# A change to a kernel

A Trainium2 kernel in raw Bass. Each change is traced through the code before it is run; then its result is given, and at the end why.

## The inputs

From the reference program:

~~~python
kernel_name = 'mk_decoder_preln_d2_seqx_r8_0bd736'
~~~

The reference program's inputs, by name, type and shape:

~~~text
x: float32 [16, 256, 128]
ctx_512: float32 [16, 64, 64]
L0_attn_in_proj_w: float32 [512, 128]
L0_attn_conv_w: float32 [256, 1, 4]
L0_attn_conv_b: float32 [256]
L0_attn_x_proj_w: float32 [40, 256]
L0_attn_dt_proj_w: float32 [256, 8]
L0_attn_dt_proj_b: float32 [256]
L0_attn_A_log: float32 [256, 16]
L0_attn_D: float32 [256]
L0_attn_out_proj_w: float32 [128, 256]
L0_attn_gate_w: float32 [8, 128]
L0_attn_w1: float32 [8, 512, 128]
L0_attn_w2: float32 [8, 128, 512]
L0_xattn_Wk: float32 [128, 128]
L0_xattn_bk: float32 [128]
L0_xattn_Wq: float32 [128, 128]
L0_xattn_bq: float32 [128]
L0_xattn_Wv: float32 [128, 128]
L0_xattn_bv: float32 [128]
L0_xattn_Wck: float32 [64, 128]
L0_xattn_bck: float32 [128]
L0_xattn_Wcq: float32 [128, 128]
L0_xattn_bcq: float32 [128]
L0_xattn_Wcv: float32 [64, 128]
L0_xattn_bcv: float32 [128]
L0_xattn_Wp: float32 [128, 128]
L0_xattn_bp: float32 [128]
L0_ffn_clip_x: float32 [1]
L0_ffn_clip_down: float32 [1]
L0_ffn_w_gate: float32 [352, 128]
L0_ffn_w_up: float32 [352, 128]
L0_ffn_w_down: float32 [128, 352]
L1_attn_w_in: float32 [128, 128]
L1_attn_w_out: float32 [128, 128]
L1_attn_w_gate: float32 [128, 128]
L1_attn_b_gate: float32 [128]
L1_attn_log_decay: float32 [64]
L1_attn_frequency: float32 [64]
L1_attn_coupling: float32 [4, 16, 16]
L1_attn_w_mlp1: float32 [512, 128]
L1_attn_b_mlp1: float32 [512]
L1_attn_w_mlp2: float32 [128, 512]
L1_attn_b_mlp2: float32 [128]
L1_attn_ln1_g: float32 [128]
L1_attn_ln1_b: float32 [128]
L1_attn_ln2_g: float32 [128]
L1_attn_ln2_b: float32 [128]
L1_xattn_ln1_g: float32 [128]
L1_xattn_ln1_b: float32 [128]
L1_xattn_ln2_g: float32 [128]
L1_xattn_ln2_b: float32 [128]
L1_xattn_a1_wq: float32 [16, 128, 32]
L1_xattn_a1_wk: float32 [16, 128, 32]
L1_xattn_a1_wv: float32 [16, 128, 32]
L1_xattn_a1_li1_w: float32 [512, 128]
L1_xattn_a1_li1_b: float32 [128]
L1_xattn_a1_lnx_g: float32 [128]
L1_xattn_a1_lnx_b: float32 [128]
L1_xattn_a1_lny_g: float32 [128]
L1_xattn_a1_lny_b: float32 [128]
L1_xattn_a1_ln3_g: float32 [128]
L1_xattn_a1_ln3_b: float32 [128]
L1_xattn_a1_li2_w: float32 [128, 512]
L1_xattn_a1_li2_b: float32 [512]
L1_xattn_a1_li3_w: float32 [512, 128]
L1_xattn_a1_li3_b: float32 [128]
L1_xattn_a2_wq: float32 [16, 128, 32]
L1_xattn_a2_wk: float32 [16, 64, 32]
L1_xattn_a2_wv: float32 [16, 64, 32]
L1_xattn_a2_li1_w: float32 [512, 128]
L1_xattn_a2_li1_b: float32 [128]
L1_xattn_a2_lnx_g: float32 [128]
L1_xattn_a2_lnx_b: float32 [128]
L1_xattn_a2_lny_g: float32 [64]
L1_xattn_a2_lny_b: float32 [64]
L1_xattn_a2_ln3_g: float32 [128]
L1_xattn_a2_ln3_b: float32 [128]
L1_xattn_a2_li2_w: float32 [128, 512]
L1_xattn_a2_li2_b: float32 [512]
L1_xattn_a2_li3_w: float32 [512, 128]
L1_xattn_a2_li3_b: float32 [128]
L1_ffn_Wr: float32 [8, 128]
L1_ffn_W1: float32 [8, 512, 128]
L1_ffn_W2: float32 [8, 128, 256]
~~~

## The kernel

This version passes the check below. Parts that the changes do not touch are left out, as marked.

~~~python
import itertools
import math
from contextlib import ExitStack
import concourse.bass as bass
from concourse import mybir
F32 = mybir.dt.float32
BF16 = mybir.dt.bfloat16
I32 = mybir.dt.int32
U32 = mybir.dt.uint32
ACT = mybir.ActivationFunctionType
ALU = mybir.AluOpType
AX_X = mybir.AxisListType.X
P = 128
NB, L = 16, 256
NT = NB * L // P
TB = L // P
C = 128
# ... lines 18 to 21 left out
def wait(eng, sem, value):
    if isinstance(value, int) and value <= 0:
        return
    eng.wait_ge(sem, value)
# ... lines 26 to 33 left out
class Steps:
# ... lines 35 to 38 left out
    def begin(self, turn):
        if isinstance(turn, int):
            if self.origin is None:
                self.base += self.n
            else:
                assert self.n == self.per_turn or self.n == 0, (self.n, self.per_turn)
                self.base = self.origin + turn * self.per_turn if not isinstance(self.turn, int) else self.base + self.n
            self.peeled = turn + 1
        else:
            if self.origin is None:
# ... lines 49 to 84 left out
class Norm:
# ... lines 86 to 105 left out
    def stats(self, nc, ve, st, turn, src):
        if isinstance(turn, int) and turn == 0:
# ... lines 108 to 152 left out
class Routed:
# ... lines 154 to 162 left out
    def send(self, nc, xs, i):
        for k, row in enumerate((self.first[:, i, :], self.second[:, i % self.ring, :])):
            nc.gpsimd.indirect_dma_start(xs, bass.IndirectOffsetOnAxis(self.idx[:, k, i:i + 1], 0), row, None).then_inc(self.sent, 16)
def mamba(nc, xres, rt, ident, dram, mtag, store):
    NS, GN = 16, 4
    NG = NS // GN
    TAPS = 4
    SP = 3 * NG
    E, T = 8, 8
    LUMPS = NT // T
# ... lines 173 to 175 left out
    xs, _, filled = store
    first12, second, map_row, map_own, idx = rt.first, rt.second, rt.map_row, rt.map_own, rt.idx
    with ExitStack() as ctx:
# ... lines 179 to 187 left out
        alog = sc.sb("alog", [P, 2, NS])
        aneg = sc.sb("aneg", [P, 2, NS])
# ... lines 190 to 216 left out
        decay = [sc.sb(f"decay{c}", [P, NS, L]) for c in range(2)]
        state = [sc.sb(f"state{s}", [P, 2, NS, L]) for s in range(2)]
# ... lines 219 to 226 left out
        before = sc.sb("before", [P, P])
# ... lines 228 to 233 left out
        both = sc.sb("both", [P, T, E])
# ... lines 235 to 254 left out
        rturnP = endsP[:, 0, :]
# ... lines 256 to 258 left out
        names = ("weights", "zeroed", "selected", "setup", "step", "h_ready", "xn_ready", "rr_ready", "turned",
# ... lines 260 to 262 left out
                 "out_ready", "oss_ready", "orr_ready", "x2_ready", "kept", "means", "shifts", "grown", "kept_part",
                 "consts", "rturned", "rowT_ready", "logits", "lgs_ready", "doubled", "chosen", "split", "shared", "ranked", "slotted",
                 "run_ready", "counted", "route_step")
        S = {n: sc.sem(n) for n in names}
        block = ctx.enter_context(nc.Block())
        def rows(buf, t):
            return buf[:, TB * t:TB * t + TB, :] if isinstance(t, int) else buf[:, bass.ds(t * TB, TB), :]
        def row(buf, t, g):
            i = t * TB + g
            return buf[:, i, :] if isinstance(i, int) else buf[:, bass.ds(i, 1), :]
        def row2(buf, t, g):
            i = t * TB + g
            return buf[:, i, :] if isinstance(i, int) else buf[:, bass.ds(i, 1), :].rearrange("p a c -> p (a c)")
        def batches(eng):
            for j in turns(eng, NB // 2, last=7):
                for s in range(2):
                    yield 2 * j + s, s, not (isinstance(j, int) and j == NB // 2 - 1 and s == 1)
        def routed(t):
            return (t - 6) // 4 if isinstance(t, int) and t in (6, 10, 14) else None
# ... lines 282 to 292 left out
        def _(pool):
# ... lines 294 to 308 left out
            def front(t):
                pool.wait_ge(S["means"], 2 * t + 2)
                wait(pool, S["xn_ready"], t)
                nc.gpsimd.tensor_tensor(norm.rstd[:], norm.var[:], norm.power[:], ALU.pow).then_inc(norm.rstd_ready, 1)
                pool.wait_ge(norm.rstd_ready, t + 1)
                rstd = norm.rstd[:, :, 0]
                nc.gpsimd.tensor_tensor(shift[:], nmean[:], rstd, ALU.mult).then_inc(S["shifts"], 1)
                st.do(nc.gpsimd.tensor_tensor(ss[:], norm.stat[:, :, 7], rstd, ALU.mult))
                st.do(nc.gpsimd.tensor_tensor(ss[:], ss[:], rstd, ALU.mult))
                st.done(nc.gpsimd.tensor_tensor(rr[:], ss[:], norm.power[:, :, 0], ALU.pow))
                st.hold(spare)
                nc.gpsimd.tensor_scalar(rr[:], rr[:], 1e12 * math.sqrt(C), None, ALU.min).then_inc(S["rr_ready"], 1)
            def split(t, s):
                pool.wait_ge(S["bc_copied"], t + 1)
                pool.wait_ge(S["high_ready"], t + 1)
                wait(pool, S["bc_ready"], (t - 1) * SP)
                st.done(nc.gpsimd.tensor_tensor(bcr[:], bc[:], bc3[s][0:32, :], ALU.subtract))
                st.hold(spare)
                st.done(nc.gpsimd.tensor_copy(bc3[s][32:64, :], bcr[:]))
                st.hold(spare)
                st.do(nc.gpsimd.tensor_copy(bcm[:], bcr[:]))
                nc.gpsimd.tensor_tensor(bc3[s][64:96, :], bcr[:], bcm[:], ALU.subtract).then_inc(S["bc3_ready"], 1)
                pool.wait_ge(S["bc3_ready"], t + 1)
                st.hold(spare)
            def lost_part(t):
                pool.wait_ge(S["kept_part"], 2 * t + 2)
                st.do(nc.gpsimd.tensor_tensor(lost[:], em[:], part[:], ALU.subtract))
                nc.gpsimd.tensor_tensor(pos[:], pos[:], lost[:], ALU.add).then_inc(S["pos_ready"], 1)
            def root_out(t):
                pool.wait_ge(S["oss_ready"], t + 1)
                wait(pool, S["x2_ready"], t)
                st.done(nc.gpsimd.tensor_tensor(orr[:], oss[:], norm.power[:, :, 0], ALU.pow))
                st.hold(spare)
                nc.gpsimd.tensor_scalar(orr[:], orr[:], 1e12, math.sqrt(C), ALU.min, ALU.mult).then_inc(S["orr_ready"], 1)
            front(0)
            split(0, 0)
            lost_part(0)
            exact = dict(allow_small_or_imprecise_dtypes=True)
            pool.iota(col[:], pattern=[[0, T], [1, E]], base=0, channel_multiplier=0, **exact).then_inc(S["consts"], 1)
            pool.iota(first12[:, :, C], pattern=[[1, NT]], base=0, channel_multiplier=NT, **exact).then_inc(S["consts"], 1)
            pool.iota(turn_w[:], pattern=[[0, E], [XW, CAP // XW]], base=0, channel_multiplier=0, **exact).then_inc(S["consts"], 1)
            pool.iota(tile_no[:], pattern=[[1, J], [0, E]], base=0, channel_multiplier=0, **exact).then_inc(S["consts"], 1)
            pool.memset(ones[:], 1.0).then_inc(S["consts"], 1)
            pool.memset(run[:], 0.0).then_inc(S["consts"], 1)
            pool.memset(before[:], 0.0).then_inc(S["consts"], 1)
            pool.wait_ge(S["consts"], 7)
            pool.affine_select(out=before[:], in_=before[:], compare_op=ALU.is_ge, fill=1.0, base=0,
                               pattern=[[-1, P]], channel_multiplier=1).then_inc(S["consts"], 1)
            pool.wait_ge(S["consts"], 8)
            pool.wait_ge(filled, 32 * BLANKS)
            def sets(lump, lo, hi):
                pool.wait_ge(S["doubled"], 2 * lump + 2)
                pool.wait_ge(S["shared"], 2 * lump + 2)
                pool.wait_ge(S["slotted"], lump + 1)
                for i in range(lump * T + lo, lump * T + hi):
# ... lines 364 to 380 stand in the diff
            nc.scalar.activation(aneg[:], alog[:], ACT.Exp).then_inc(S["setup"], 1)
            def norm_in(t):
                ac.wait_ge(S["shifts"], t + 1)
                wait(ac, S["grown"], t)
                for g in range(TB):
                    ins = nc.scalar.activation(h[:, g, :], row2(xres, t, g), ACT.Identity, bias=shift[:, g:g + 1],
                                               scale=norm.rstd[:, g, :])
                ins.then_inc(S["h_ready"], 1)
            def unit(t, s):
                ac.wait_ge(S["rr_ready"], t + 1)
                ac.wait_ge(S["h_ready"], t + 1)
                wait(ac, S["turned"], t - 1)
                wait(ac, S["kept"], t - 1)
                for g in range(TB):
                    ins = nc.scalar.activation(xn[s][:, g, :], h[:, g, :], ACT.Copy, scale=rr[:, g:g + 1])
                ins.then_inc(S["xn_ready"], 1)
            def size_out(t):
                ac.wait_ge(S["out_ready"], t + 1)
                wait(ac, S["orr_ready"], t)
                for g in range(TB):
                    ins = nc.scalar.activation(osq[:, g, :], outP[:, g, :], ACT.Square, accum_out=oss[:, g:g + 1])
                ins.then_inc(S["oss_ready"], 1)
            def store(t):
                ac.wait_ge(S["orr_ready"], t + 1)
# ... lines 405 to 415 stand in the diff
                mine = first12[:, lump * T:lump * T + T, :]
                wait(ac, rt.sent, 16 * 2 * T * lump)
                nc.scalar.activation(second[:, :, 0:C], mine[..., 0:C], ACT.Copy).then_inc(S["doubled"], 1)
                nc.scalar.activation(second[:, :, C], mine[..., C], ACT.Copy, bias=float(CAP)).then_inc(S["doubled"], 1)
                ac.wait_ge(S["split"], lump + 1)
                for k in range(2):
                    nc.scalar.activation(first12[:, lump * T:lump * T + T, C + 1] if k == 0 else second[:, :, C + 1], apart[:], ACT.Sigmoid, scale=1.0 - 2.0 * k
                                         ).then_inc(S["shared"], 1)
            def turn_in(t):
                ac.wait_ge(S["turned"], t + 1)
                wait(ac, S["projected"], 2 * t)
                nc.scalar.activation(xnT[:, TAPS - 1:], turnP, ACT.Copy).then_inc(S["xnT_ready"], 1)
            def front(t, s, done):
                ac.wait_ge(S["projected"], 2 * t + 1)
                wait(ac, S["yT_ready"], t - 1)
                for c in range(2):
                    ins = nc.scalar.activation(u[s][:, c, :], xmP[:, c, :], ACT.Silu, bias=convb[:, c:c + 1])
                ins.then_inc(S["u_ready"], 1)
                if done is not None:
                    size_out(done)
                ac.wait_ge(S["projected"], 2 * t + 2)
                nc.scalar.activation(sres[s][:], resP[:], ACT.Silu).then_inc(S["sres_ready"], 1)
                ac.wait_ge(S["dbl_ready"], t + 1)
                nc.scalar.activation(dtT[:], dblP[0:8, 1, :], ACT.Copy).then_inc(S["dt_copied"], 1)
                wait(ac, S["bc3_ready"], t)
                wait(ac, S["bc_ready"], (t - 1) * SP)
                nc.scalar.activation(bc3[s][0:32, :], dblP[0:32, 0, :], ACT.Copy).then_inc(S["high_ready"], 1)
                nc.scalar.activation(bc[:], dblP[0:32, 0, :], ACT.Copy).then_inc(S["bc_copied"], 1)
            def soft(t):
                ac.wait_ge(S["pre_ready"], t + 1)
                wait(ac, S["delta_ready"], t)
                wait(ac, S["pos_ready"], t)
                for c in range(2):
                    nc.scalar.activation(pos[:, c, :], xmP[:, c, :], ACT.Relu, bias=dtb[:, c:c + 1]
                                         ).then_inc(S["mag_ready"], 1)
                    nc.scalar.activation(mag[:, c, :], xmP[:, c, :], ACT.Abs, bias=dtb[:, c:c + 1]
                                         ).then_inc(S["mag_ready"], 1)
                ac.wait_ge(S["mag_ready"], 4 * t + 4)
                nc.scalar.activation(em[:], mag[:], ACT.Exp, scale=-1.0).then_inc(S["em_ready"], 1)
                ac.wait_ge(S["em_ready"], t + 1)
                nc.scalar.activation(part[:], em[:], ACT.Copy, bias=1.0).then_inc(S["kept_part"], 1)
                ac.wait_ge(S["kept_part"], 2 * t + 1)
                nc.scalar.activation(part[:], part[:], ACT.Copy, bias=-1.0).then_inc(S["kept_part"], 1)
            def logarithm(t):
                wait(ac, S["delta_ready"], t)
                nc.scalar.activation(lg[:], em[:], ACT.Ln, bias=1.0).then_inc(S["lg_ready"], 1)
            def decays(t, c, lo, hi):
                if c == 0:
                    ac.wait_ge(S["delta_ready"], t + 1)
                    if isinstance(t, int) and t == 0:
                        ac.wait_ge(S["setup"], 2)
                        ac.wait_ge(S["zeroed"], 4)
                if lo == 0:
                    wait(ac, S["scanned"], 2 * t + c - 1)
                for n in range(lo, hi):
                    ins = nc.scalar.activation(decay[c][:, n, 1:], delta[:, c, 1:], ACT.Exp, scale=aneg[:, c, n:n + 1])
                if hi == NS:
                    ins.then_inc(S["decayed"], 1)
            norm_in(0)
            unit(0, 0)
            turn_in(0)
            front(0, 0, None)
            soft(0)
            logarithm(0)
            for t, s, more in batches(ac):
# ... lines 481 to 507 stand in the diff
            pe.wait_ge(S["weights"], LOADED)
            def spread(t, s, k):
                r = t * SP + k
                wait(pe, S["bc_used"], r - 1)
                if k == 0:
                    pe.wait_ge(S["bc3_ready"], t + 1)
                line = GN * k if k < 2 * NG else GN * (k - NG)
                for n in range(GN):
                    ins = nc.tensor.matmul(bcP[k % 2][:, n, :], sel[:, line + n, :], bc3[s][:], start=True, stop=True)
                ins.then_inc(S["bc_ready"], 1)
            def front_in(t, s):
                pe.wait_ge(S["xn_ready"], t + 1)
                wait(pe, S["sres_ready"], t)
                for g in range(TB):
                    ins = nc.tensor.transpose(turnP[:, g * P:(g + 1) * P], xn[s][:, g, :], ident[:])
                ins.then_inc(S["turned"], 1)
                pe.wait_ge(S["xnT_ready"], t + 1)
                wait(pe, S["delta_ready"], t)
                for c in range(2):
                    for k in range(TAPS):
                        ins = nc.tensor.matmul(xmP[:, c, :], wtap[:, k, c * P:(c + 1) * P], xnT[:, k:k + L],
                                               start=(k == 0), stop=(k == TAPS - 1))
                ins.then_inc(S["projected"], 1)
                wait(pe, S["sres_ready"], t)
                for c in range(2):
# ... lines 533 to 549 stand in the diff
                    for c in range(2):
# ... lines 551 to 569 stand in the diff
                    nc.tensor.matmul(rankP[:, g:T, :], ones[:], both[:, 0:T - g, :], start=False, stop=False, skip_group_check=True)
# ... lines 571 to 577 stand in the diff
                    ins = nc.tensor.matmul(outP[:, g, :], ident[:], xn[s][:, g, :], start=(g == 0), stop=False)
                ins.then_inc(S["kept"], 1)
            def sums(t, s, c, lo, hi):
                pe.wait_ge(S["bc_used"], t * SP + (1 + c) * NG + (hi + GN - 1) // GN)
                if lo == 0 and c == 0:
                    wait(pe, S["yT_ready"], t)
                for n in range(lo, hi):
                    ins = nc.tensor.matmul(ysumP[:, c, :], ident[:], state[s][:, c, n, :], start=(n == 0),
                                           stop=(n == NS - 1))
                if hi == NS:
                    ins.then_inc(S["summed"], 1)
# ... lines 589 to 601 stand in the diff
                    carry(t - 1, 1 - s)
                if first:
                    spread(t, s, 2)
                    spread(t, s, 3)
                if more:
                    front_in(t + 1, 1 - s)
                spread(t, s, 4)
                spread(t, s, 5)
# ... lines 610 to 616 stand in the diff
                spread(t, s, 8)
                sums(t, s, 0, 2, 4)
                spread(t, s, 9)
                sums(t, s, 0, 4, NS)
                spread(t, s, 10)
                spread(t, s, 11)
                if more:
                    spread(t + 1, 1 - s, 0)
                    sums(t, s, 1, 0, 1)
                    spread(t + 1, 1 - s, 1)
                    sums(t, s, 1, 1, 6)
                    spread(t + 1, 1 - s, 2)
                    sums(t, s, 1, 6, 12)
                    spread(t + 1, 1 - s, 3)
# ... lines 631 to 640 stand in the diff
        @block.vector
        def _(ve):
            ve.wait_ge(S["setup"], 1)
            nc.vector.tensor_scalar(aneg[:], aneg[:], -1.0, None, ALU.mult).then_inc(S["setup"], 1)
            st = Steps(ve, S["step"])
            st.begin(0)
            for k in range(TAPS):
                ins = nc.vector.tensor_tensor(wtap[:, k, :], win[:, 0:256], conv[:, k, :], ALU.mult)
            ins.then_inc(S["setup"], 1)
            def stats(t):
                if isinstance(t, int) and t == 0:
                    ve.wait_ge(norm.power_ready, 2)
                wait(ve, S["rr_ready"], t)
                st.hold(norm.cell)
                for g in range(TB):
                    st.done(nc.vector.bn_stats(norm.stat[:, g, 0:6], row(xres, t, g)))
                st.hold(norm.cell)
                for g in range(TB):
                    st.done(nc.vector.bn_aggr(norm.stat[:, g, 6:8], norm.stat[:, g, 0:6]))
                st.sync()
                nc.vector.tensor_scalar(norm.var[:], norm.stat[:, :, 7:8], EPS, None, ALU.add).then_inc(S["means"], 1)
                nc.vector.tensor_scalar(nmean[:], norm.stat[:, :, 6], -1.0, None, ALU.mult).then_inc(S["means"], 1)
            def grow(t):
                ve.wait_ge(S["h_ready"], t + 1)
                nc.vector.tensor_tensor(rows(xres, t), rows(xres, t), h[:], ALU.add).then_inc(S["grown"], 1)
            def front4(t, s):
                ve.wait_ge(S["lg_ready"], t + 1)
                ve.wait_ge(S["pos_ready"], t + 1)
                wait(ve, S["decayed"], 2 * t)
                nc.vector.tensor_tensor(delta[:], pos[:], lg[:], ALU.add).then_inc(S["delta_ready"], 1)
                ve.wait_ge(S["delta_ready"], t + 1)
                nc.vector.tensor_tensor(du[:], delta[:], u[s][:], ALU.mult).then_inc(S["du_ready"], 1)
            def inputs(t, s, g):
                r = t * SP + g
                ve.wait_ge(S["bc_ready"], r + 1)
                if g == 0:
                    ve.wait_ge(S["du_ready"], t + 1)
                for c in range(2):
                    ins = nc.vector.tensor_tensor(state[s][:, c, GN * g:GN * g + GN, :], bcP[g % 2][:],
                                                  du[:, c:c + 1, :].to_broadcast([P, GN, L]), ALU.mult)
                    if c == 0:
                        st.done(ins)
                ins.then_inc(S["bc_used"], 1)
            def scan(t, s, c):
                ve.wait_ge(S["decayed"], 2 * t + c + 1)
                if c == 0:
                    ve.wait_ge(S["bc_used"], t * SP + NG)
                flat = lambda b: b[:].rearrange("p n l -> p (n l)")
                cells = state[s][:, c].rearrange("p n l -> p (n l)")
                nc.vector.tensor_tensor_scan(cells, flat(decay[c]), cells, 0.0, ALU.mult, ALU.add
                                             ).then_inc(S["scanned"], 1)
            def outputs(t, s, c, g):
                k = (1 + c) * NG + g
                ve.wait_ge(S["bc_ready"], t * SP + k + 1)
# ... lines 695 to 708 left out
            def choose(lump):
                ve.wait_ge(S["lgs_ready"], 4 * lump + 4)
                if lump == 0:
                    ve.wait_ge(S["consts"], 8)
                wide = [P, T, E]
                mine = lgs[:, lump * T:lump * T + T, :]
# ... lines 715 to 727 left out
                wait(ve, S["shared"], 2 * lump)
                nc.vector.tensor_tensor(apart[:], top[:, 0, :, 0], top[:, 1, :, 0], ALU.subtract).then_inc(S["split"], 1)
            def slots(lump):
                ve.wait_ge(S["ranked"], lump + 1)
                rst.do(nc.vector.tensor_tensor(found[:], hot[:], rankP.unsqueeze(1).to_broadcast([P, 2, T, E]), ALU.mult))
                rst.do(nc.vector.tensor_reduce(at[:], found[:], AX_X, ALU.add))
                nc.vector.scalar_tensor_tensor(out=idx[:, :, lump * T:lump * T + T], in0=which[:, :, :, 0], scalar=float(CAP), in1=at[:],
# ... lines 735 to 740 left out
            for t, s, more in batches(ve):
                st.begin(t)
                first = isinstance(t, int) and t == 0
                inputs(t, s, 0)
                if routed(t) is not None:
                    choose(routed(t))
                if more:
# ... lines 748 to 750 left out
                if routed(t) is not None:
# ... lines 752 to 755 left out
                if more:
# ... lines 757 to 763 left out
                if more:
                    front4(t + 1, 1 - s)
            gate(NB - 1, 1)
            choose(LUMPS - 1)
            slots(LUMPS - 1)
# ... lines 769 to 789 left out
def mlp(nc, xres, ident, dram, tag, src, dst):
# ... lines 791 to 794 left out
    with ExitStack() as ctx:
# ... lines 796 to 809 left out
        names = ("front_loaded", "loaded", "step", "tail_step", "xn_ready", "turned", "xT_ready", "hidden", "acted", "out", "out_used")
        S = {n: sc.sem(n) for n in names}
        block = ctx.enter_context(nc.Block())
        def row(buf, t, g):
            i = t * G + g
            return buf[:, i, :] if isinstance(i, int) else buf[:, bass.ds(i, 1), :]
        def rows(buf, t):
            return buf[:, G * t:G * t + G, :] if isinstance(t, int) else buf[:, bass.ds(t * G, G), :]
# ... lines 818 to 821 left out
        def first(t):
            return isinstance(t, int) and t == 0
        def within(t, d):
            return not isinstance(t, int) or t + d < N
# ... lines 826 to 836 left out
        def _(ac):
            def turn_in(t, s):
                ac.wait_ge(S["turned"], t + 1)
# ... lines 840 to 853 left out
        def _(pe):
            pe.wait_ge(S["front_loaded"], 32)
            def turn(t, s):
# ... lines 857 to 860 left out
                ins.then_inc(S["turned"], 1)
# ... lines 862 to 884 left out
        def _(ve):
            st = Steps(ve, S["step"])
            def front(t, s):
                wait(ve, S["turned"], t - 1)
                norm.rows(nc, ve, st, t, lambda g: row(src, t, g), lambda g: xn[s][:, g, :])
                st.sync()
                nc.vector.tensor_copy(seen[:], xn[s][:, 0, 0:1]).then_inc(S["xn_ready"], 1)
# ... lines 892 to 900 left out
            front(0, 0)
            front(1, 1)
            ve.wait_ge(S["loaded"], 48)
            for t, s in groups(ve):
# ... lines 905 to 910 left out
                if within(t, 2):
                    front(t + 2, s)
            take(N - 1, (N - 1) % 2)
def mlp_route(nc, xres, ident, dram, tag, mtag, src, rt, store):
# ... lines 915 to 922 left out
    xs, _, filled = store
    first, second, map_row, map_own, idx = rt.first, rt.second, rt.map_row, rt.map_own, rt.idx
    with ExitStack() as ctx:
# ... lines 926 to 941 left out
        before = sc.sb("before", [P, P])
# ... lines 943 to 948 left out
        both = sc.sb("both", [P, G, E])
# ... lines 950 to 967 left out
        names = ("front_loaded", "loaded", "consts", "step", "xn_ready", "turned", "xT_ready", "hidden", "acted", "out", "out_used",
                 "normed", "rturned", "rowT_ready", "doubled", "logits", "chosen", "split", "shared", "ranked", "slotted", "run_ready", "counted")
        S = {n: sc.sem(n) for n in names}
# ... lines 971 to 981 left out
        def _(pool):
# ... lines 983 to 988 left out
            for k, row in enumerate((first, second)):
                pool.iota(row[:, :, C], pattern=[[1, NT]], base=CAP * k, channel_multiplier=NT, **exact).then_inc(S["consts"], 1)
# ... lines 991 to 1013 left out
        def _(ac):
            def turn_in(t):
                ac.wait_ge(S["turned"], t + 1)
# ... lines 1017 to 1044 left out
        def _(pe):
            pe.wait_ge(S["front_loaded"], 32)
            def turn(t):
# ... lines 1048 to 1051 left out
                ins.then_inc(S["turned"], 1)
# ... lines 1053 to 1104 left out
        def _(ve):
# ... lines 1106 to 1109 left out
            def front(t):
                norm.scaled(nc, ve, st, t, lambda g: tile(src, t, g), lambda g: xn[t % 2][:, g, :])
                st.sync()
                nc.vector.tensor_copy(seen[:], xn[t % 2][:, 0, 0:1]).then_inc(S["xn_ready"], 1)
# ... lines 1114 to 1146 left out
            for t in range(2):
                norm.stats(nc, ve, st, t, lambda g: tile(src, t, g))
                front(t)
# ... lines 1150 to 1152 left out
            for t in range(N + 4):
# ... lines 1154 to 1168 left out
                if t + 2 < N:
                    ve.wait_ge(S["turned"], t + 1)
                    front(t + 2)
# ... lines 1172 to 1189 left out
class Prepare:
# ... lines 1191 to 1199 left out
    def row(self, buf, b, g):
        i = b * TB + g
        return buf[:, i, :] if isinstance(i, int) else buf[:, bass.ds(i, 1), :]
    def rows(self, buf, b):
        return buf[:, TB * b:TB * b + TB, :] if isinstance(b, int) else buf[:, bass.ds(b * TB, TB), :]
# ... lines 1205 to 1207 left out
    def step(self, ve, st, b, k):
        nc, last = self.nc, k == self.norms
        if k > 0:
            read = self.src if k == 1 else self.dst
            write = self.hat if last else self.dst
            self.norm.scaled(nc, ve, st, b * self.norms + k - 1, lambda g: self.row(read, b, g), lambda g: self.row(write, b, g))
            if self.affine and k == self.norms - 1:
# ... lines 1215 to 1219 left out
                if self.add_to is not None:
                    st.done(nc.vector.tensor_tensor(self.rows(self.add_to, b), self.rows(self.add_to, b), mine, ALU.add))
        if not last:
            read = self.src if k == 0 else self.dst
            self.norm.stats(nc, ve, st, b * self.norms + k, lambda g: self.row(read, b, g))
# ... lines 1225 to 1227 left out
def attend_self(nc, ident, dram, tag, hat, base, dst, kind, D, ln, bias, src, affine=None, twice=False):
# ... lines 1229 to 1239 left out
    with ExitStack() as ctx:
# ... lines 1241 to 1274 left out
        names = ["loaded", "values_spread", "values_out", "bo_ready", "biased", "masks", "zeroed", "bias_ready", "ident16_ready", "step", "pool_step", "staged", "scores",
                 "maxed", "exped", "turned", "probT_ready", "pv", "o_out", "recip", "expanded"]
# ... lines 1277 to 1279 left out
        S = {n: sc.sem(n) for n in names}
# ... lines 1281 to 1284 left out
        def rows(buf, t):
            return buf[:, TB * t:TB * t + TB, :] if isinstance(t, int) else buf[:, bass.ds(t * TB, TB), :]
# ... lines 1287 to 1290 left out
        def first(t):
            return isinstance(t, int) and t == 0
        def last(t):
            return isinstance(t, int) and t == NB - 1
        def cap(x):
            return min(x, NB) if isinstance(x, int) else x
# ... lines 1297 to 1373 left out
        def _(ac):
# ... lines 1375 to 1423 left out
            def exps(t, s, p):
                i = p % 2
                n = t * PAIRS + p
                wait(ac, S["turned"], n - 1)
# ... lines 1428 to 1457 left out
        def _(pe):
# ... lines 1459 to 1523 left out
            def turn(t, s, p):
# ... lines 1525 to 1530 left out
                ins.then_inc(S["turned"], 1)
# ... lines 1532 to 1579 left out
        def _(ve):
# ... lines 1581 to 1596 left out
            def turn_out(t, s, p):
                i = p % 4
                ve.wait_ge(S["turned"], t * PAIRS + p + 1)
# ... lines 1600 to 1653 left out
def attend_cross(nc, ident, dram, tag, hat, base, dst, D, ln, bias, ctx_ln, affine=None, add_to=None):
# ... lines 1655 to 1663 left out
    with ExitStack() as ctx:
# ... lines 1665 to 1702 left out
        names = ["loaded", "biased", "sel_ready", "zeroed", "bias_ready", "cstep", "step", "pool_step", "staged", "scores", "maxed",
                 "subbed", "exped", "turned", "probT_ready", "pv", "densed", "o_out", "recip", "expanded", "yT_mm", "yT_ready",
# ... lines 1705 to 1708 left out
        S = {n: sc.sem(n) for n in names}
# ... lines 1710 to 1713 left out
        def rows(buf, t):
            return buf[:, TB * t:TB * t + TB, :] if isinstance(t, int) else buf[:, bass.ds(t * TB, TB), :]
# ... lines 1716 to 1719 left out
        def known(t):
            return isinstance(t, int)
# ... lines 1722 to 1750 left out
        def _(pool):
# ... lines 1752 to 1810 left out
            for t, s in batches(pool):
                st.begin(t)
                more = not (known(t) and t + 2 >= NB)
                if not (known(t) and t == 0):
                    expand(t - 1)
                if affine and more:
# ... lines 1817 to 1819 left out
                if affine and more:
                    prep.norm.root(nc, pool, 2 * t + 5)
                if more:
# ... lines 1823 to 1827 left out
        def _(ac):
# ... lines 1829 to 1871 left out
            def exps(t, s, u):
                i = u % 2
                n = t * U + u
                wait(ac, S["turned"], n - 1)
# ... lines 1876 to 1878 left out
            def turn_out(t, s, u):
                i = u % 2
                ac.wait_ge(S["turned"], t * U + u + 1)
# ... lines 1882 to 1908 left out
        def _(pe):
# ... lines 1910 to 1961 left out
            def turn(t, s, u):
# ... lines 1963 to 1968 left out
                ins.then_inc(S["turned"], 1)
# ... lines 1970 to 2102 left out
def stage3(nc, xres, ident, dram):
    I = 352
# ... lines 2105 to 2111 left out
    with ExitStack() as ctx:
# ... lines 2113 to 2148 left out
        names = ("loaded", "filled", "flat", "step", "w_q", "w_turned", "wT", "sig_ready", "xmax_ready", "xall_ready",
                 "xq_ready", "turned", "xqT_ready", "diag_ready", "wdrow_turned", "wdrow_ready", "gate", "up", "silu_ready",
                 "hid_ready", "hmax_ready", "hall_ready", "hq_ready", "out", "out_used", "id16", "y_ready")
        S = {n: sc.sem(n) for n in names}
# ... lines 2153 to 2157 left out
        def rows(buf, t, n=G):
            return buf[:, n * t:n * t + n, :] if isinstance(t, int) else buf[:, bass.ds(t * n, n), :]
        def row(buf, t, g):
            i = t * G + g
            return buf[:, i, :] if isinstance(i, int) else buf[:, bass.ds(i, 1), :]
        def cols(ap, t):
            return ap[..., t * W:t * W + W] if isinstance(t, int) else ap[..., bass.ds(t * W, W)]
# ... lines 2165 to 2187 left out
        def _(ac):
# ... lines 2189 to 2200 left out
            for t, s in pairs(ac):
                ac.wait_ge(S["turned"], t + 1)
# ... lines 2203 to 2210 left out
        def _(pe):
# ... lines 2212 to 2223 left out
            for t, s in pairs(pe):
# ... lines 2225 to 2228 left out
                ins.then_inc(S["turned"], 1)
# ... lines 2230 to 2248 left out
        def _(ve):
# ... lines 2250 to 2272 left out
            for t in turns(ve, N):
                st.begin(t)
                norm.rows(nc, ve, st, t, lambda g: row(xres, t, g), lambda g: row(xn, t, g))
# ... lines 2276 to 2288 left out
            for t, s in pairs(ve):
                wait(ve, S["turned"], t - 1)
# ... lines 2291 to 2335 left out
def stage4(nc, xres, ident, dram):
# ... lines 2337 to 2349 left out
    with ExitStack() as ctx:
# ... lines 2351 to 2404 left out
        names = ("ln_loaded", "front_loaded", "wave_loaded", "loaded", "blocks", "zeroed", "consts", "ones_ready", "powers", "mag_ready",
                 "magp_ready", "ang_ready", "trig_ready", "table_ready", "table_out", "mats_ready", "hand_ready", "weff_mm",
                 "weff_ready", "step", "back_step", "pool_step", "var_ready", "rs_ready", "xn_ready", "turned", "xT_ready",
                 "beta_mm", "beta_ready", "gate_mm", "gate_ready", "states", "states_out", "staged", "cturned", "cT_ready", "h_mm",
                 "x1_ready", "var2_ready", "rstd2_ready", "n2_ready", "n2_turned", "x2T_ready", "hidden", "acted", "out", "out_used")
        S = {n: sc.sem(n) for n in names}
# ... lines 2411 to 2487 left out
        def _(ac):
# ... lines 2489 to 2493 left out
            def turn_in(t):
                ac.wait_ge(S["turned"], t + 1)
# ... lines 2496 to 2539 left out
        def _(pe):
# ... lines 2541 to 2543 left out
            def turn(t):
# ... lines 2545 to 2548 left out
                ins.then_inc(S["turned"], 1)
# ... lines 2550 to 2640 left out
        def _(ve):
# ... lines 2642 to 2654 left out
            def scaled(t):
                s = t % 2
                ve.wait_ge(S["rs_ready"], t + 1)
                wait(ve, S["turned"], t - 1)
# ... lines 2659 to 2705 left out
            ve.wait_ge(S["turned"], N)
            st.sync()
            def front(t):
                mine = rows(xres, t)
                ve.wait_ge(S["h_mm"], t + 1)
                rest.do(nc.vector.tensor_tensor(gh[:], tiled(hP), rows(gate, t), ALU.mult))
                nc.vector.tensor_tensor(x1[:], gh[:], rows(x0, t), ALU.add).then_inc(S["x1_ready"], 1)
                ve.wait_ge(S["x1_ready"], t + 1)
                stats(rest, 0, lambda g: x1[:, g, :], S["var2_ready"])
                rest.do(nc.vector.tensor_tensor(mine, mine, x1[:], ALU.add))
                rest.done(nc.vector.tensor_tensor(mine, mine, b2[:].unsqueeze(1).to_broadcast([P, G, C]), ALU.add))
# ... lines 2717 to 2728 left out
            for t in range(2):
                front(t)
                scaled2(t)
            for t in range(N):
                if t + 2 < N:
                    front(t + 2)
# ... lines 2735 to 2763 left out
def sparse(nc, xres, ident, dram, tag, glu, store, src=None, rt=None, final=None):
# ... lines 2765 to 2768 left out
    D = C + 2
# ... lines 2770 to 2774 left out
    xs, acc, filled = store
    with ExitStack() as ctx:
# ... lines 2777 to 2780 left out
        norm = Norm(sc, "n_", G) if src is None and rt is None else None
        row = None if rt else sc.sb("row", [P, 2, NT, D])
# ... lines 2783 to 2785 left out
            before = sc.sb("before", [P, P])
# ... lines 2787 to 2795 left out
            both = sc.sb("both", [P, NT, E])
# ... lines 2797 to 2822 left out
        back = sc.sb("back", [P, 2, NT, C]) if rt else row[:, :, :, 0:C]
# ... lines 2824 to 2827 left out
        names = ("weights", "consts", "step", "tail_step", "normed", "turned", "xnT_ready", "logits", "doubled", "apart", "exped",
                 "shares", "chosen", "ranked", "idx_ready", "map_ready", "sent", "xT_turned", "xT_ready", "hidden",
                 "gated", "acted", "summed", "scaled", "added", "stored")
        S = {n: sc.sem(n) for n in names}
# ... lines 2832 to 2835 left out
        def rows(buf, t, g):
            i = t * G + g
            return buf[:, i, :] if isinstance(i, int) else buf[:, bass.ds(i, 1), :]
        def group(buf, t):
            return buf[:, t * G:t * G + G, :] if isinstance(t, int) else buf[:, bass.ds(t * G, G), :]
        def tiles(eng):
            for q in turns(eng, J // B, first=2, last=1):
                for s in range(B):
                    yield q * B + s, s, q, (isinstance(q, int) and q == 0 and s == 0), (
                        isinstance(q, int) and q == J // B - 1 and s == B - 1)
        def entry(table, j):
            return table[0:1, j:j + 1] if isinstance(j, int) else table[0:1, bass.ds(j, 1)]
        @block.sync
        def _(sp):
# ... lines 2850 to 2863 left out
            for j, s, q, first, last in tiles(sp):
# ... lines 2865 to 2867 left out
                if not (rt and isinstance(j, int) and j < B):
# ... lines 2869 to 2875 left out
            if final is not None:
# ... lines 2877 to 2881 left out
        def send(pool):
# ... lines 2883 to 2890 left out
            pool.iota(row[:, :, :, C], pattern=[[CAP, 2], [1, NT]], base=0, channel_multiplier=NT,
# ... lines 2892 to 2907 left out
            for t in range(NT):
                for k in range(2):
                    nc.gpsimd.indirect_dma_start(xs, bass.IndirectOffsetOnAxis(idx[:, k, t:t + 1], 0), row[:, k, t, :],
# ... lines 2911 to 2927 left out
        def _(ve):
            st = Steps(ve, S["step"])
            def front(t):
                if src is None:
                    norm.rows(nc, ve, st, t, lambda g: rows(xres, t, g), lambda g: rows(row[:, 0], t, g)[..., 0:C])
                else:
                    for g in range(G):
                        st.done(nc.vector.tensor_copy(rows(row[:, 0], t, g)[..., 0:C], rows(src, t, g)))
                st.sync()
                nc.vector.tensor_copy(count[:, 0:1], ends[:, 0:1]).then_inc(S["normed"], 1)
            def route():
# ... lines 2939 to 2974 left out
                nc.vector.tensor_copy(row[:, 0, :, C + 1], share[:, :, 0]).then_inc(S["shares"], 1)
                nc.vector.tensor_tensor(row[:, 1, :, C + 1], share[:, :, 0], ex[:, :, 0], ALU.mult
# ... lines 2977 to 3012 left out
            if not rt:
                st.do(nc.vector.memset(ends[:], 0.0))
                for t in turns(ve, N):
                    st.begin(t)
                    front(t)
                st = Steps(ve, S["tail_step"])
                route()
# ... lines 3020 to 3041 left out
        def _(ac):
            for j in turns(ac, 0 if rt else N // 2):
                for s in range(2):
                    t = j * 2 + s
                    ac.wait_ge(S["turned"], t + 1)
                    wait(ac, S["logits"], t - 1)
                    nc.scalar.activation(xnT[s][:], turnP[s][:], ACT.Copy).then_inc(S["xnT_ready"], 1)
                    nc.scalar.activation(group(row[:, 1], t)[..., 0:C], group(row[:, 0], t)[..., 0:C], ACT.Copy
# ... lines 3050 to 3062 left out
        def route(pe):
            pe.wait_ge(S["weights"], 16)
            for t in range(N):
                s = t % 2
                pe.wait_ge(S["normed"], t + 1)
                wait(pe, S["xnT_ready"], t - 1)
                for g in range(G):
                    ins = nc.tensor.transpose(turnP[s][:, g * P:(g + 1) * P], row[:, 0, t * G + g, 0:C], ident[:])
                ins.then_inc(S["turned"], 1)
                pe.wait_ge(S["xnT_ready"], t + 1)
                for g in range(G):
                    ins = nc.tensor.matmul(gateP[:, 0, t * G + g, :], xnT[s][:, g * P:(g + 1) * P], wr[:], start=True,
                                           stop=True)
                ins.then_inc(S["logits"], 1)
            pe.wait_ge(S["chosen"], 1)
            pe.wait_ge(S["consts"], 11)
            nc.tensor.matmul(gateP[:, 0], before[:], both[:], start=True, stop=True)
            nc.tensor.matmul(gateP[:, 1], ones[:], both[:], start=True, stop=True).then_inc(S["ranked"], 1)
        @block.tensor
        def _(pe):
            if not rt:
                route(pe)
# ... lines 3085 to 3151 left out
        ident = sc.sb("ident", [P, P])
# ... lines 3153 to 3175 left out
def kernel(**inputs):
# ... lines 3177 to 3179 left out
    laid = lay_out({k: np.asarray(v) for k, v in inputs.items() if NEEDED is None or k in NEEDED}, np)
# ... lines 3181 to 3190 left out
~~~

## The check

Each version is built for the chip and then run in the instruction-level simulator with its race detector on. The run must end, and the outputs must be finite and agree with the reference within bounds. A version can fail by a data race, a semaphore race, a deadlock, NaN or inf, wrong values, a read of memory that it has not written, or a refusal by the build. The simulator fills memory that was never written with NaN and refuses most reads of bytes that still belong to an earlier tile.

## Change 1, to the kernel above

~~~diff
--- before.py
+++ after.py
@@ -364,17 +364,20 @@
                     rt.send(nc, xs, i)
             for t, s, more in batches(pool):
                 st.begin(t)
+                lot, k = ((t - 7) // 4, (t - 7) % 4) if t >= 7 else (None, 0)
                 if more:
                     front(t + 1)
+                if lot is not None and k < 3:
+                    sets(lot, 3 * k, 3 * k + 2)
+                if more:
                     split(t + 1, 1 - s)
                     lost_part(t + 1)
                 if not (isinstance(t, int) and t == 0):
                     root_out(t - 1)
-                if isinstance(t, int) and t >= 7 and (t - 7) % 4 < 3:
-                    k = (t - 7) % 4
-                    sets((t - 7) // 4, 3 * k, min(3 * k + 3, T))
+                if lot is not None and k < 2:
+                    sets(lot, 3 * k + 2, 3 * k + 3)
             root_out(NB - 1)
-            sets(2, 3, T)
+            sets(LUMPS - 2, 3, T)
         @block.scalar
         def _(ac):
             ac.wait_ge(S["weights"], LOADED)
@@ -405,11 +408,11 @@
                 for g in range(TB):
                     ins = nc.scalar.activation(row2(first12, t, g)[:, 0:C], outP[:, g, :], ACT.Copy, scale=orr[:, g:g + 1])
                 ins.then_inc(S["x2_ready"], 1)
-            def route_in(t):
-                ac.wait_ge(S["x2_ready"], t + 1)
+            def rows_in(t):
                 ac.wait_ge(S["rturned"], t + 1)
                 wait(ac, S["logits"], t)
                 nc.scalar.activation(rowT[:], rturnP, ACT.Copy).then_inc(S["rowT_ready"], 1)
+            def gates_in(t):
                 ac.wait_ge(S["logits"], t + 1)
                 nc.scalar.activation(rows(lgs, t), gateP, ACT.Copy).then_inc(S["lgs_ready"], 1)
             def shares(lump):
@@ -481,27 +484,33 @@
                 decays(t, 0, 0, NS)
                 if not isinstance(t, int) or t >= 2:
                     store(t - 2)
-                    route_in(t - 2)
                 if more:
                     norm_in(t + 1)
+                    decays(t, 1, 0, 4)
                     unit(t + 1, 1 - s)
-                    decays(t, 1, 0, 2)
+                    decays(t, 1, 4, 6)
                     turn_in(t + 1)
-                    decays(t, 1, 2, 13)
-                    front(t + 1, 1 - s, None if isinstance(t, int) and t == 0 else t - 1)
+                    decays(t, 1, 6, NS)
+                    front(t + 1, 1 - s, None if t == 0 else t - 1)
+                    if t >= 2:
+                        rows_in(t - 2)
                     soft(t + 1)
-                    decays(t, 1, 13, NS)
+                    if t >= 2:
+                        gates_in(t - 2)
                     logarithm(t + 1)
                     if routed(t) is not None:
                         shares(routed(t))
                 else:
                     decays(t, 1, 0, NS)
                     size_out(t - 1)
-            store(NB - 2)
-            route_in(NB - 2)
-            size_out(NB - 1)
-            store(NB - 1)
-            route_in(NB - 1)
+                    rows_in(t - 2)
+                    gates_in(t - 2)
+            for t in (NB - 2, NB - 1):
+                if t == NB - 1:
+                    size_out(t)
+                store(t)
+                rows_in(t)
+                gates_in(t)
             shares(LUMPS - 1)
         @block.tensor
         def _(pe):
@@ -533,17 +542,21 @@
                     ins = nc.tensor.matmul(resP[:, c, :], win[:, 256 + c * P:256 + (c + 1) * P], xnT[:, TAPS - 1:],
                                            start=True, stop=True)
                 ins.then_inc(S["projected"], 1)
-            def front_out(t, s):
+            def front_out(t, s, turned):
                 pe.wait_ge(S["u_ready"], t + 1)
                 for w, m, j in ((xp_dt, 8, 1), (xp_bc, 32, 0)):
                     for c in range(2):
                         ins = nc.tensor.matmul(dblP[0:m, j, :], w[:, c, :], u[s][:, c, :], start=(c == 0), stop=(c == 1))
                 ins.then_inc(S["dbl_ready"], 1)
+                if turned is not None:
+                    turn_rows(turned)
                 pe.wait_ge(S["dt_copied"], t + 1)
                 pe.wait_ge(S["bc_copied"], t + 1)
                 for c in range(2):
                     ins = nc.tensor.matmul(xmP[:, c, :], dtw[:, c * P:(c + 1) * P], dtT[:], start=True, stop=True)
                 ins.then_inc(S["pre_ready"], 1)
+                if turned is not None:
+                    gates(turned)
             def out(t):
                 pe.wait_ge(S["yT_ready"], t + 1)
                 for g in range(TB):
@@ -551,19 +564,22 @@
                         ins = nc.tensor.matmul(outP[:, g, :], yT[:, c, g * P:(g + 1) * P], wout[:, c, :],
                                                start=False, stop=(g == TB - 1 and c == 1))
                 ins.then_inc(S["out_ready"], 1)
-            def route(t):
+            def turn_rows(t):
                 pe.wait_ge(S["x2_ready"], t + 1)
+                if t < NB - 2:
+                    pe.wait_ge(S["oss_ready"], t + 2)
+                wait(pe, S["lgs_ready"], t)
                 for g in range(TB):
-                    ins = nc.tensor.transpose(rturnP[:, g * P:(g + 1) * P], row(first12, t, g)[..., 0:C] if isinstance(t, int) else
-                                              row(first12, t, g).rearrange("p a c -> p (a c)")[:, 0:C], ident[:])
+                    ins = nc.tensor.transpose(rturnP[:, g * P:(g + 1) * P], row(first12, t, g)[:, 0:C], ident[:])
                 ins.then_inc(S["rturned"], 1)
+            def gates(t):
                 pe.wait_ge(S["rowT_ready"], t + 1)
                 for g in range(TB):
                     ins = nc.tensor.matmul(gateP[:, g, :], rowT[:, g * P:(g + 1) * P], wr[:], start=True, stop=True)
                 ins.then_inc(S["logits"], 1)
             def ranks(lump):
                 pe.wait_ge(S["chosen"], lump + 1)
-                pe.wait_ge(S["lgs_ready"], NB if lump == LUMPS - 1 else 4 * lump + 5)
+                pe.wait_ge(S["lgs_ready"], 4 * lump + 4)
                 wait(pe, S["run_ready"], lump)
                 nc.tensor.matmul(rankP, before[:], both[:], start=True, stop=False, skip_group_check=True)
                 for g in range(1, T):
@@ -571,7 +587,7 @@
                 nc.tensor.matmul(rankP, ones[:], run[:].unsqueeze(1).to_broadcast([P, T, E]), start=False, stop=True,
                                  skip_group_check=True).then_inc(S["ranked"], 1)
             def carry(t, s):
-                wait(pe, S["lgs_ready"], t)
+                wait(pe, S["lgs_ready"], t if t == NB - 1 else t - 1)
                 if routed(t + 1) is not None:
                     pe.wait_ge(S["slotted"], routed(t + 1) + 1)
                 for g in range(TB):
@@ -589,13 +605,11 @@
             pe.wait_ge(S["setup"], 3)
             pe.wait_ge(S["selected"], 3)
             front_in(0, 0)
-            front_out(0, 0)
+            front_out(0, 0, None)
             spread(0, 0, 0)
             spread(0, 0, 1)
             for t, s, more in batches(pe):
                 first = isinstance(t, int) and t == 0
-                if not isinstance(t, int) or t >= 2:
-                    route(t - 2)
                 if routed(t) is not None:
                     ranks(routed(t))
                 if not first:
@@ -610,7 +624,10 @@
                 if not first:
                     out(t - 1)
                 if more:
-                    front_out(t + 1, 1 - s)
+                    front_out(t + 1, 1 - s, t - 2 if t >= 2 else None)
+                else:
+                    turn_rows(t - 2)
+                    gates(t - 2)
                 spread(t, s, 6)
                 spread(t, s, 7)
                 sums(t, s, 0, 0, 2)
@@ -631,10 +648,12 @@
                     sums(t, s, 1, 12, NS)
                 else:
                     sums(t, s, 1, 0, NS)
-            route(NB - 2)
+            turn_rows(NB - 2)
+            gates(NB - 2)
             carry(NB - 1, 1)
             out(NB - 1)
-            route(NB - 1)
+            turn_rows(NB - 1)
+            gates(NB - 1)
             ranks(LUMPS - 1)
             pe.wait_ge(S["run_ready"], LUMPS)
             nc.tensor.matmul(gateP[:, 0, :], ones[:], run[:], start=True, stop=True).then_inc(S["counted"], 1)
~~~

### Trace

1. Hunks, in order.
 - Pool loop: `sets` is cut into `3*k..3*k+2` before `split`, and `3*k+2..3*k+3` after `root_out`; the tail becomes `sets(LUMPS - 2, 3, T)`. Touches `first12`, `second`, `idx`, DMA semaphore `rt.sent`.
 - ACT helpers: `route_in` becomes `rows_in` (rturnP to `rowT`) and `gates_in` (gateP to `lgs`); the `x2_ready` wait is gone.
 - ACT loop: `store(t-2)` stays after `decays(t, 0)`; `rows_in(t-2)` moves behind `front`, `gates_in(t-2)` behind `soft`; the decay pieces are recut; the tail is rearranged.
 - PE `front_out` takes `turned` and calls `turn_rows` and `gates` inside.
 - PE `route` is split; `turn_rows` gains waits on `oss_ready` and `lgs_ready`; the slice form changes.
 - `ranks` waits `4 * lump + 4`; `carry` waits `lgs_ready` of `t - 1` except at NB-1.
 - PE loop: `route(t-2)` leaves the head of the turn; the new calls sit after `out(t-1)`; the tail is split.

2. Is `t` always an integer, as `if t >= 7` and `t < NB - 2` require? `batches` uses `turns(eng, NB // 2, last=7)`, eight pairs. The body of `turns` is left out, but `routed(t)` acts only on integer 6, 10 and 14, and the passing code needs those turns for lumps 0 to 2. That fits full unrolling: one first pair plus seven last.

3. Pool ranges. t=7 gives lot 0, k 0: rows 0,1 then 2. t=8: 3,4 then 5. t=9: 6,7, no third piece. t=10: k=3, nothing. t=11..13 repeat for lot 1. t=15: lot 2, k 0: rows 0,1,2, then the tail `sets(2, 3, 8)`. Each row is sent once. Lot 0 waits `doubled` 2, `shared` 2, `slotted` 1, produced from turn 6. `shares(1)` at ACT turn 10 waits `rt.sent` 16*2*8 = 256, which Pool turn 9 completes. Its sends precede `split(10)`, and their inputs do not depend on ACT turn 10. Counts agree.

4. Does the inner handshake on PE and ACT deadlock? Take t=2. PE: `carry(1)`, `front_in(3)`, `out(1)`, `front_out(3, 1-s, 0)`. After `dbl_ready` 4, `turn_rows(0)` waits `x2_ready` 1, `oss_ready` 2 and `lgs_ready` 0. ACT in turn 2 does `store(0)` (x2_ready 1), then in `front(3, ., 1)` `size_out(1)` after `out_ready` 2, giving `oss_ready` 2, before it waits on `dbl_ready`. ACT finishes `dt_copied` and `bc_copied`, then `rows_in(0)` waits `rturned` 1. PE has issued that. PE then writes xmP and increments `pre_ready`, then `gates(0)` waits `rowT_ready` 1. ACT runs `soft(3)` and `gates_in(0)`. No cycle.

5. At t=15 `more` is false: PE calls `turn_rows(13)` after `out(14)`, needing `oss_ready` 15, which ACT's else branch supplies with `size_out(14)` before `rows_in(13)`. At the tail, `turn_rows(14)` needs `x2_ready` 15, supplied by `store(14)`; `carry(15)` waits `lgs_ready` 15, from `gates_in(14)`. Then ACT runs `size_out(15)` and `store(15)`. The tail closes.

6. `ranks(0)` at t=6 waits `lgs_ready` 4: `gates_in(3)` runs in ACT turn 5. `choose(0)` asks for the same 4. `ranks(3)` asks for 16, met by `gates_in(15)`. The slice `row(first12, t, g)[:, 0:C]` is [P, C] for integer t. These close.

7. Who protects outP across batches? It has no batch index: `carry` writes `outP[:, g, :]` with `start=(g == 0)`, `out` adds, `size_out` reads, and `store` reads again. In turn t PE runs `carry(t-1)`, overwriting what `out(t-2)` left. ACT reads those sums in `store(t-2)`, also in turn t, after `decays(t, 0, 0, NS)`. An edge from `store(t-2)` to `carry(t-1)` is therefore needed.

8. The old edge: `route(t-2)` headed the PE turn and waited `x2_ready` t-1, incremented by `store(t-2)`. In addition `carry(t-1)` waited `lgs_ready` t-1, incremented by `route_in(t-2)` behind that store. Both sources ordered the read before the overwrite.

9. The new edge, at t=2: `carry(1)` runs `wait(pe, S["lgs_ready"], t if t == NB - 1 else t - 1)` with argument 1, hence value 0, which `wait` skips. `routed(2)` is None, so there is no `slotted` wait. `turn_rows(0)`, with `x2_ready` 1, now comes later, inside `front_out(3)`. At t=8, `carry(7)` waits `lgs_ready` 6, that is `gates_in(5)` of ACT turn 7; `store(6)` belongs to ACT turn 8. The wait is one batch short of the store.

10. Could an indirect chain supply it? Before `carry(1)`, PE finished turn 1: `spread(2, ., 3)` waits `bc_used` 26, so DVE did two `inputs` of batch 2. `inputs(2, ., 0)` needs `du_ready` 3, which comes from `front4(2)`, needing `lg_ready` 3 and `pos_ready` 3. Those come from ACT turn 1 (`soft(2)`, `logarithm(2)`) and Pool turn 1. `sums(1, ., 1, 12, NS)` needs only `bc_used` of batch 1. Lines 748 to 750 on DVE, around the second `inputs`, are left out; only a wait there on `h_ready` 4 could reach past `store(0)`. No printed line gives that edge. `gate(1)` cannot precede the second `inputs`, because its sums follow `spread(2, ., 3)` on PE.

11. Can the overlap actually happen? ACT reaches `store(0)` in turn 2 only after 16 Exp activations of 255 elements. By the ScalarE page of the Trainium skill each element costs 0.833 ns plus a fixed part, so several microseconds pass. PE needs only the two `inputs` steps before `carry(1)`, so the overwrite may well precede the read. The PSUM page of the Trainium skill adds that a TensorE write and a ScalarE read in one bank and quadrant collide unless semaphore-guarded.

12. Remaining places: `turn_rows(t-2)` follows `out(t-1)` on PE and waits for `size_out(t-1)`, so it neither cuts into an open outP accumulation nor runs beside that read. The previous rturnP read is covered by `wait(pe, S["lgs_ready"], t)`. `rows_in` lacks `x2_ready`, but `rturned` implies it.

13. Weighing: the counts close without a deadlock. The unordered pair is `store(t-2)` reading outP on ACT and `carry(t-1)` writing it on PE, first at t=2. Lost sums would also give wrong values, but the race detector meets the unordered access first. The forecast is a data race on PSUM, with some doubt left by the omitted DVE lines.

Verdict before the run: it fails with a data race (chance of passing: 12 in 100).

### Result

The version failed with a data race.

~~~text
PsumBankConflict: PSUM bank conflict (core 0): PE WRITE(s1_endsP) and the earlier Activation READ(s1_endsP) both use PSUM bank 4, partitions 0-31, and nothing orders them: the earlier instruction is Activation instruction #142 and engine PE is only synchronized with Activation instructions through #124.
Prior Instruction I-1155 : ACT Activation out=[dt.float32@m1r_first_set+130:[[4160, 128], [1, 128]]] in=[dt.float32@s1_endsP_set+384:[[512, 128], [1, 128]], 0, dt.float32@s1_orr_set+1:[[2, 128], [1, 1]], 0] func=ActivationFunctionType.Copy  update:S[s1_x2_ready]++1
Current Instruction I-2662 :  PE Matmult out=[dt.float32@s1_endsP_set+256:[[512, 128], [1, 128]]] in=[dt.float32@s1_xn1_set:[[256, 128], [1, 128]], dt.float32@ident_set:[[128, 128], [1, 128]]] start_tensor_calc=True stop_tensor_calc=False tile_size=(128, 128) tile_position=(0, 0) 
~~~

## Trying a fix

Step 9 found it. I-1155 is the g=1 read of `store(0)` (`s1_endsP_set+384`, #142); I-2662 is the g=0 write of `carry(1)` (+256), with PE synchronized through #124. The wait belongs before `ranks`, whose `rankP` likely shares bank 4 and lost the same guard.

~~~diff
--- before.py
+++ after.py
@@ -611,4 +611,5 @@
             for t, s, more in batches(pe):
                 first = isinstance(t, int) and t == 0
+                wait(pe, S["x2_ready"], t - 1)
                 if routed(t) is not None:
                     ranks(routed(t))
~~~

Count t-1 of `x2_ready` is reached by `store(t-2)`, so both `ranks` and `carry(t-1)` follow its outP reads. The old `route(t-2)` waited for that count at the same place, and `store(t-2)` needs nothing from PE turn t, so a new deadlock is unlikely. `lgs_ready` and `oss_ready` still cover the other reads. The left-out bank layout and DVE lines leave some risk of a second hidden fault. Chance of passing: 85 in 100.

The patched version passed the check.

The run confirms that the wait orders `carry(t-1)` behind `store(t-2)`; the patched version was not run on a chip. The patch cures the fault and keeps the split of `route` and its later calls. `carry` follows next on PE, so only `ranks` gives up an overlap with `store`. That part rests on the left-out place of `rankP`, and no run tested it alone. The wait could also head `carry`, with one more in `ranks` if the bank is shared.

## Why change 1 failed

The deciding rule is from the PSUM page of the Trainium skill: a TensorE write and a ScalarE read of one bank and quadrant must be ordered by semaphores, by a direct wait or through a chain of waits. Before the change waits gave it, among them `route(t-2)` on `x2_ready` ahead of `carry(t-1)`, and the `lgs_ready` wait in `carry`, raised behind the store. On a chip an actual overlap means `PSUM_COLLISION` and wrong data.

The trace in hindsight. The forecast of a data race was right, and steps 7 to 9 decided it.

Step 6 said of `ranks` "These close". The count of 4 is reachable, but lowering 5 to 4, with `route(4)` no longer ahead of `ranks(0)`, also dropped the order of `ranks(0)` behind `store(4)`, which the step never tested. Whether that is a second conflict depends on where `rankP` lies, which is left out. The patched version restores that order: at t=6 PE waits for `x2_ready` 5 ahead of `ranks(0)`.

Step 10 rested on left-out DVE lines. Its "only a wait there on `h_ready` 4 could reach past `store(0)`" is false: a wait on `x2_ready` 1 would too. The message of the first run settles the doubt, since PE was not synchronized up to the read.

Step 11's overwrite before the read is not what that run showed: the message calls the Activation read earlier, and the fault is the missing order.

To carry over. When a change moves or lowers a PE wait, list every ACT or DVE access, read or write, to the same PSUM bank and quadrant that the old wait covered, also through queue order. Check that each is still ordered before PE's next write there, also at the trips where the new value is 0 and the wait is skipped.
